# A change to a kernel

A Trainium2 kernel in raw Bass. Each change is traced through the code before it is run; then its result is given, and at the end why.

## The inputs

The reference program's inputs, by name, type and shape:

~~~text
L0_attn_x: float32 [4, 2048, 256]
L0_attn_Wq: float32 [256, 256]
L0_attn_Wk: float32 [256, 256]
L0_attn_Wv: float32 [256, 256]
L0_attn_Wb: float32 [16, 256]
L0_attn_Wo: float32 [256, 256]
L0_attn_conv_q: float32 [256, 4]
L0_attn_conv_k: float32 [256, 4]
L0_attn_conv_v: float32 [256, 4]
L0_attn_o_norm_w: float32 [16]
L0_ffn_gate_w: float32 [32, 256]
L0_ffn_gate_bias: float32 [32]
L0_ffn_expert_gate: float32 [32, 128, 256]
L0_ffn_expert_up: float32 [32, 128, 256]
L0_ffn_expert_down: float32 [32, 256, 128]
L0_ffn_shared_gate: float32 [256, 256]
L0_ffn_shared_up: float32 [256, 256]
L0_ffn_shared_down: float32 [256, 256]
L1_attn_A_log: float32 [16]
L1_attn_B: float32 [16, 256]
L1_attn_C: float32 [256, 16]
L1_attn_D: float32 [256]
L1_attn_W_delta: float32 [256, 256]
L1_attn_b_delta: float32 [256]
L1_ffn_weight: float32 [256, 256]
L1_ffn_bias: float32 [256]
~~~

## The kernel

This version passes the check below. Parts that the changes do not touch are left out, as marked.

~~~python
import concourse.bass as bass
from concourse import mybir
from contextlib import ExitStack
import itertools
B, D, H, HD = 4, 256, 16, 16
P = 128
G = D // P
TB = 128
CH = 32
NC = TB // CH
N = B * TB
KC = 4
# ... lines 13 to 20 left out
ROW = D + 3 * TOPK
# ... lines 22 to 36 left out
        bank = banks[turn % len(banks)]
# ... lines 38 to 42 left out
        bank, use = self.place[name, i]
# ... lines 44 to 46 left out
        bank, use = self.place[name, i]
# ... lines 48 to 54 left out
    def wait(self, engine, back=0):
# ... lines 56 to 64 left out
def stages(j, NB):
    on = {s: j + ahead for s, ahead in (("A", 2), ("B", 1), ("C", 0), ("P", -1)) if 0 <= j + ahead < NB}
    if "P" in on and on["P"] + 1 in (NB * 11 // 16, NB):
        on["H"] = int(on["P"] + 1 == NB)
    return on
def network_kernel(nc, x, wproj, wo, wdelta, wb_state, wgate, wc_state, wshared, wexp, wquant, sel,
# ... lines 71 to 121 left out
    with ExitStack() as ctx:
# ... lines 123 to 129 left out
        identity = sb("identity", [P, P])
# ... lines 131 to 168 left out
        zeros = sb("zeros", [P, 2 * ROW])
# ... lines 170 to 173 left out
        w_proj = sb1("w_proj", [P, G, 4, D])
# ... lines 175 to 185 left out
        a_c = sb1("a_c", [P, CH, 2 * H])
        tu = sb1("tu", [P, 2, CH, CH])
        tmp = sb1("tmp", [P, 2 * 240])
        tt = sb1("tt", [P, 2, CH, 2 * H])
        pt = sb1("pt", [P, 2, NC, H, CH])
# ... lines 191 to 208 left out
        before = sb1("before", [P, P])
# ... lines 210 to 214 left out
        o_rs = sb1("o_rs", [P, NC * H])
        xT1 = sb1("xT1", [P, G, N])
        stats, mv, std, off = ({ph: sb1(f"{name}_{ph}", [P, NC] + tail) for ph in ("pre", "route")}
# ... lines 218 to 267 left out
        for ph in ("tail", "quant"):
            for room, name, tail in ((stats, "stats", [6]), (mv, "mv", [2]), (std, "std", []), (off, "off", [])):
                room[ph] = sb(f"{name}_{ph}", [P, NC] + tail)
        ps = ctx.enter_context(nc.psum_tensor("ps", [P, 8, 512], F32))
        ST, AP, RU, QP = 3, 4, 6, 7
# ... lines 273 to 280 left out
        s_var, s_ln, s_std, s_off, s_xn = ({ph: sem(f"{name}_{ph}") for ph in PHASES}
# ... lines 282 to 286 left out
        s_ready = sem("s_ready")
        s_wqr = sem("s_wqr")
        s_hist = sem("s_hist")
        s_conv = sem("s_conv")
        s_silu = sem("s_silu")
        s_sq = sem("s_sq")
        s_n2s = sem("s_n2s")
        s_nln = sem("s_nln")
        s_norm = sem("s_norm")
        s_kn = sem("s_kn")
        s_prod = sem("s_prod")
        s_nq = sem("s_nq")
        s_kne = sem("s_kne")
        s_ap = sem("s_ap")
        s_apf = sem("s_apf")
        s_tt = sem("s_tt")
        s_r = sem("s_r")
        s_qs = sem("s_qs")
        s_kt = sem("s_kt")
        s_bv = sem("s_bv")
        s_oT = sem("s_oT")
        s_rev = sem("s_rev")
        s_tr = sem("s_tr")
        s_uev = sem("s_uev")
        s_ku = sem("s_ku")
        s_pu = sem("s_pu")
        s_sev = sem("s_sev")
        s_oev = sem("s_oev")
        s_osq = sem("s_osq")
        s_ored = sem("s_ored")
        s_oln = sem("s_oln")
        s_orn = sem("s_orn")
        s_on = sem("s_on")
        s_took = sem("s_took")
        s_idx = sem("s_idx")
        s_diag = sem("s_diag")
        s_route = sem("s_route")
        s_x1 = sem("s_x1")
        s_scat = [sem(f"s_scat{n}") for n in range(UNDER)]
        s_dA, s_dB, s_dP, s_dT = (sem(f"s_d{n}") for n in "ABPT")
        s_tabf = sem("s_tabf")
        s_tab = sem("s_tab")
        s_ztab = sem("s_ztab")
        s_zero = sem("s_zero")
        s_ends = [sem(f"s_ends{h}") for h in range(HALVES)]
        s_xt = [sem(f"s_xt{n}") for n in range(NX)]
        s_wr = [sem(f"s_wr{n}") for n in range(NW)]
        s_2s = sem("s_2s")
        s_ys = [sem(f"s_ys{n}") for n in range(NY)]
        s_yg = [sem(f"s_yg{n}") for n in range(NG)]
        s_comb = sem("s_comb")
        s_spi = sem("s_spi")
        s_sp = sem("s_sp")
        s_da = sem("s_da")
        s_hs = sem("s_hs")
        s_store = [sem(f"s_store{n}") for n in range(2)]
        s_d3, s_dq, s_dR = sem("s_d3"), sem("s_dq"), sem("s_dR")
        constants = ((identity[:], ident), (a_log[:], alog),
                     (o_norm[:], onorm), (w_proj[:], wproj), (conv_w[:], convw), (ones_head[:], heads),
                     (w_o[:], wo), (w_gate[:], wgate), (gbias_row[:], gbrow), (lower_tri[:], lower),
                     (w_shared[:], wshared), (bias_row[:, 0:D], brow[0:1, :]),
                     (bias_row[:, D:2 * D], brow[0:1, :]),
                     (ones_mean[:], mean), (b_delta[:], bdelta))
        later = ((qa0.rearrange("p (o d) -> p o d", d=D), wquant), (w_delta[:], wdelta), (w_bs[:], wb_state), (d_diag[:].rearrange("p k d -> p (k d)"), drow))
        later += tuple((w_cs[32 * b:32 * b + 32, :], wc_state[32 * b:32 * b + 32, b * D:(b + 1) * D])
                           for b in range(B))
        ALL_CONST = 16 * len(constants)
        ALL_LATER = 16 * len(later)
        CHUNKS = NC * NB
        SENT = NC * TOPK
        def scattered(engine, n):
            for m in range(UNDER):
                engine.wait_ge(s_scat[m], 16 * ((n + UNDER - 1 - m) // UNDER))
        block = ctx.enter_context(nc.Block())
        def quad(b):
            return slice(32 * b, 32 * b + 32)
        def by_quadrant(dram, sbuf):
            for b in range(B):
                yield dram[b].rearrange("(c t) d -> t c d", t=CH), sbuf[quad(b)]
        @block.tensor
# ... lines 367 to 373 stand in the diff
                    pe.wait_ge(s_xe[bank], use)
                return bank
            def done(last, bank):
                last.then_inc(s_xf[bank], 1)
            banks, tile_banks = (0, 1, 2), TILE_BANKS
            def turn_rows(name, i, src, *gs):
                for g in gs or range(G):
                    bank = into(f"{name}{g}", i)
                    for c in range(NC):
                        last = pe.transpose(ps[:, bank, c * P:(c + 1) * P], src[:, c, g * P:(g + 1) * P],
                                            identity[:])
                    done(last, bank)
            def pairs(i, c):
                pe.wait_ge(s_kne, 2 * (i + 1))
                pe.wait_ge(s_nq, i + 1)
                pe.wait_ge(s_apf, NC * i + c)
                for b in range(B):
                    for e in range(2):
                        for g in range(G):
                            at = slice(b * TB + c * CH, b * TB + (c + 1) * CH)
                            for q in range(4):
                                last = pe.matmul(ps[quad(q), AP + g, b * 128 + e * 64:b * 128 + e * 64 + 64],
                                                 kne[quad(q), e, g, at], nq[quad(q), i % 2, :, g, at],
                                                 start=True, stop=True)
                last.then_inc(s_ap, 1)
            def from_state(j, c):
                n = NC * j + c
                pe.wait_ge(s_nq, j + 1)
                pe.wait_ge(s_sev, n + 1)
                if n:
                    pe.wait_ge(s_uev, n)
                    pe.wait_ge(s_oev, n)
                for kind, bank in ((0, RU), (1, QP)):
                    for g in range(G):
                        for b in range(B):
                            for q in range(4):
                                last = pe.matmul(ps[quad(q), bank, 32 * (4 * g + b):32 * (4 * g + b) + 32],
                                                 nq[quad(q), j % 2, kind, g, b * TB + c * CH:b * TB + (c + 1) * CH],
                                                 s_sb[quad(q), g, b, :], start=kind == 0 or (g == 0 and b == 0),
                                                 stop=kind == 0, skip_group_check=kind == 1)
# ... lines 414 to 419 stand in the diff
                pe.wait_ge(s_tt, 2 * j + c // 2 + 1)
                for u in range(H):
                    for q in range(4):
# ... lines 423 to 428 stand in the diff
                pe.wait_ge(s_uev, n + 1)
                pe.wait_ge(s_kt, j + 1)
                for g in range(G):
                    for b in range(B):
                        for q in range(4):
                            last = pe.matmul(ps[quad(q), ST, 32 * (4 * g + b):32 * (4 * g + b) + 32],
                                             kt[quad(q), j % 2, g, b, c, :],
                                             u_sb[quad(q), 32 * (4 * g + b):32 * (4 * g + b) + 32],
                                             start=False, stop=True, skip_group_check=True)
                last.then_inc(s_ku, 1)
            def to_output(j, c):
                n = NC * j + c
                pe.wait_ge(s_uev, n + 1)
                pe.wait_ge(s_apf, n + 1)
                for u in range(H):
                    for q in range(4):
# ... lines 445 to 450 stand in the diff
                turn_rows("XT", i, xn, g)
            def project(i, *ns):
                for n in ns:
                    w, g = n // G, n % G
                    ring.emptied(pe, "XT0", i)
                    ring.emptied(pe, "XT1", i)
                    bank = into(f"PROJ{n}", i)
                    for k in range(G):
                        last = pe.matmul(ps[:, bank, :], w_proj[:, k, w, g * P:(g + 1) * P], xT[:, k, :],
                                         start=k == 0, stop=k == G - 1)
                    done(last, bank)
            def norms(i, *ns):
                for n in ns:
                    bank = into(f"NORM{n}", i)
                    pe.wait_ge(s_sq, 4 * i + n + 1)
                    done(pe.matmul(ps[:, bank, :], ones_head[:], sq[:, n, :], start=True, stop=True), bank)
            def attention(p, *ms):
                pe.wait_ge(s_oT, p + 1)
                for m in ms:
                    bank = into(f"WO{m}", p)
                    for c in (2 * m, 2 * m + 1):
                        for k in range(G):
                            last = pe.matmul(ps[:, bank, (c % 2) * D:(c % 2 + 1) * D], oT[:, k, c * P:(c + 1) * P],
                                             w_o[:, k, :], start=k == 0, stop=k == G - 1)
                    done(last, bank)
            def route_turn(p, g):
                pe.wait_ge(s_xn["route"], p + 1)
                turn_rows("RT", p, xn_r[:, p % NR, :, 0:D], g)
            def logits(p):
                bank = into("LG", p)
                ring.emptied(pe, "RT0", p)
                ring.emptied(pe, "RT1", p)
                for c in range(NC):
                    for k in range(G):
                        last = pe.matmul(ps[:, bank, c * E:(c + 1) * E], xT1[:, k, c * P:(c + 1) * P],
                                         w_gate[:, k, :], start=k == 0, stop=k == G - 1)
                done(last, bank)
            def shared_up(p, name, part, n):
                ring.emptied(pe, "RT0", p)
                ring.emptied(pe, "RT1", p)
                bank = into(f"{name}{n}", p)
                for k in range(G):
                    at = part * G * EI + k * EI
                    last = pe.matmul(ps[:, bank, :], w_shared[:, n, at:at + EI], xT1[:, k, :],
                                     start=k == 0, stop=k == G - 1)
                done(last, bank)
            def shared_down(p):
                ring.emptied(pe, "SU0", p)
                ring.emptied(pe, "SU1", p)
                for m in range(2):
                    bank = into(f"SD{m}", p)
                    for c in (2 * m, 2 * m + 1):
                        for n in range(SHARED):
                            last = pe.matmul(ps[:, bank, (c % 2) * D:(c % 2 + 1) * D], h_s[:, n, c * P:(c + 1) * P],
                                             w_shared[:, n, 2 * G * EI:], start=n == 0, stop=n == SHARED - 1)
                            if c == 2 * m + 1 and n == SHARED - 1:
                                done(last, bank)
                            yield
            def ranks(p):
                pe.wait_ge(s_took, p + 1)
                bank = into("RK", p)
                pe.matmul(ps[:, bank, 0:NC * E], before[:], took[:].rearrange("p c e -> p (c e)"),
                          start=True, stop=False)
                done(pe.matmul(ps[:, bank, 0:NC * E], ones_all[:], macc[:, 0:NC, :].rearrange("p c e -> p (c e)"),
                               start=False, stop=True), bank)
            def tables(h):
                bank = into("CN", h)
                done(pe.matmul(ps[:, bank, 0:E], ones_all[:], macc[:, NC, :], start=True, stop=True), bank)
                if h:
                    slots(2)
                pe.wait_ge(s_tabf, h + 1)
                bank = into("TB", h)
                done(pe.transpose(ps[0:8, bank, 0:P], tab_f[:].rearrange("p w q -> p (w q)"), identity[:]), bank)
                pe.wait_ge(s_diag, h + 1)
                bank = into("BC", h)
                done(pe.matmul(ps[:, bank, 0:NQ * P], ones_all[:], diag[:].rearrange("p q n -> p (q n)"),
                               start=True, stop=True), bank)
            for j in range(-2, NB):
                on = stages(j, NB)
                a, b_, p = on.get("A"), on.get("B"), on.get("P")
# ... lines 531 to 536 stand in the diff
                for _ in down:
                    pass
                if C:
                    solved(j, 0)
                if Bs:
                    pairs(b_, 1)
                if Ps:
                    attention(p, 0)
                    attention(p, 1)
                if Bs:
                    pairs(b_, 2)
                if C:
                    to_state(j, 0)
                if A:
                    input_turn(a, 0)
                    input_turn(a, 1)
                if Bs:
                    pairs(b_, 3)
                if Ps:
                    route_turn(p, 1)
                if A:
                    project(a, 2)
                if C:
                    to_output(j, 0)
                if A:
                    project(a, 3)
                if C:
                    from_state(j, 1)
                if A:
                    project(a, 0)
                    project(a, 5)
                if Ps:
                    route_turn(p, 0)
                if A:
                    project(a, 1)
                if C:
                    solved(j, 1)
                if Ps:
                    shared_up(p, "SG", 0, 0)
                if C:
                    to_state(j, 1)
                if Ps:
                    shared_up(p, "SU", 1, 0)
                if C:
                    to_output(j, 1)
                if A:
                    project(a, 7)
                    project(a, 4)
                if Ps:
                    shared_up(p, "SG", 0, 1)
                if C:
                    from_state(j, 2)
                if Ps:
                    logits(p)
                    shared_up(p, "SU", 1, 1)
                if C:
                    solved(j, 2)
                if A:
                    project(a, 6)
                if C:
                    to_state(j, 2)
                    to_output(j, 2)
                if A:
                    norms(a, 0)
                if C:
                    from_state(j, 3)
                if A:
                    norms(a, 1)
                    norms(a, 3)
                    norms(a, 2)
                if C:
                    solved(j, 3)
# ... lines 609 to 614 stand in the diff
                    tables(on["H"])
            def turn_tile(t):
                pe.wait_ge(s_xt[t % NX], 16 * (t // NX + 1))
                bank = into("T", t)
                for k in range(G):
                    for r in range(parts(t)):
                        last = pe.transpose(ps[:, bank, k * TILE + r * P:k * TILE + (r + 1) * P],
                                            xt[:, t % NX, r, k * P:(k + 1) * P], identity[:])
                done(last, bank)
            def up_tile(t):
                w = weights_of[t]
                pe.wait_ge(s_wr[w % NW], 16 * (w // NW + 1))
                ring.emptied(pe, "T", t)
                bank = into("GU", t)
                wide = parts(t) * P
                for half in range(2):
                    for k in range(G):
                        at = half * G * EI + k * EI
                        last = pe.matmul(ps[:, bank, half * TILE:half * TILE + wide], wr[:, w % NW, at:at + EI],
                                         xT2[:, t % NH, k, 0:wide], start=k == 0, stop=k == G - 1)
                done(last, bank)
            def down_tile(t):
                ring.emptied(pe, "GU", t)
                bank = into("YT", t)
                for r in range(parts(t)):
                    last = pe.matmul(ps[:, bank, r * D:(r + 1) * D], h2[:, t % NH, r * P:(r + 1) * P],
                                     wr[:, weights_of[t] % NW, 2 * G * EI:], start=True, stop=True)
                done(last, bank)
            def slots(n):
                for _ in range(n):
                    t = next(tiles, None)
                    if t is None:
                        return
                    if t < NT:
                        up_tile(t)
                    if t >= LAG:
                        down_tile(t - LAG)
                    if t + LEAD < NT:
                        turn_tile(t + LEAD)
            p = NB - 1
            pe.wait_ge(s_sev, CHUNKS + 1)
            pe.wait_ge(s_apf, CHUNKS)
            pe.wait_ge(s_uev, CHUNKS)
            pe.wait_ge(s_oev, CHUNKS)
            tiles = iter(range(NT + LAG))
            for _ in shared_down(p - 1):
                pass
            for t in range(LEAD):
                turn_tile(t)
            slots(2)
            attention(p, 0)
            attention(p, 1)
            slots(3)
            route_turn(p, 1)
            route_turn(p, 0)
            slots(1)
            shared_up(p, "SG", 0, 0)
            shared_up(p, "SU", 1, 0)
            shared_up(p, "SG", 0, 1)
            logits(p)
            shared_up(p, "SU", 1, 1)
            slots(4)
            ranks(p)
            for _ in shared_down(p):
                pass
            slots(4)
            tables(1)
            tile_banks = ALONE_BANKS
            slots(NTH[0] - EARLY)
            tile_banks = TILE_BANKS
            def delta_turns(i):
                pe.wait_ge(s_xn["tail"], i + 1)
                turn_rows("XT3", i, xa)
            def deltas(i):
                ring.emptied(pe, "XT30", i)
                ring.emptied(pe, "XT31", i)
                for g in range(G):
                    bank = into(f"DP{g}", i)
                    for k in range(G):
                        last = pe.matmul(ps[:, bank, :], w_delta[:, k, g * P:(g + 1) * P], xT3[:, k, :],
# ... lines 695 to 717 left out
            def quant_rows(i, *ms):
                for m in ms:
                    bank = into(f"QO{m}", i)
                    pe.matmul(ps[:, bank, :], ones_all[0:1, :], bias_row[0:1, :], start=True, stop=False,
                              skip_group_check=True)
# ... lines 723 to 727 left out
                    for c in (2 * m, 2 * m + 1):
                        for k in range(G):
                            last = pe.matmul(ps[:, bank, (c % 2) * D:(c % 2 + 1) * D],
                                             quantT[:, k, c * P:(c + 1) * P], w_quant[:, k, :],
                                             start=False, stop=True, skip_group_check=True)
                    done(last, bank)
            def skips(i):
                for m in range(2):
                    bank = into(f"Y{m}", i)
                    for c in (2 * m, 2 * m + 1):
                        for k in range(G):
                            at = (c % 2) * D + k * P
                            pe.matmul(ps[:, bank, at:at + P], xT3[:, k, c * P:(c + 1) * P], d_diag[:, k, :],
                                      start=c % 2 == 0 and k == 0, stop=False, skip_group_check=True)
            def outputs(i):
                pe.wait_ge(s_hs, i + 1)
                for m in range(2):
                    bank = ring.place[f"Y{m}", i][0]
                    for c in (2 * m, 2 * m + 1):
                        for b in range(B):
                            last = pe.matmul(ps[quad(b), bank, (c % 2) * D:(c % 2 + 1) * D],
                                             hs[quad(b), c * CH:(c + 1) * CH], w_cs[quad(b), :],
                                             start=False, stop=True, skip_group_check=True)
                    done(last, bank)
            pe.wait_ge(s_wqr, 1)
            for g in range(G):
                bank = into(f"WQ{g}", 0)
                for n in range(G):
                    last = pe.transpose(ps[:, bank, n * P:(n + 1) * P],
                                        qa0[:, n * D + g * P:n * D + (g + 1) * P], identity[:])
# ... lines 758 to 797 left out
        def _(sp):
# ... lines 799 to 819 left out
            for h in range(HALVES):
                sp.dma_start(xs[h][E * CAP:E * CAP + TILE, :].rearrange("(p r) d -> p (r d)", r=2), zeros[:])\
                    .then_inc(s_zero, 16)
            def clear_end(h, e):
                sp.wait_ge(s_ztab, h + 1)
                at = sp.value_load(ztab[0:1, h, e:e + 1], min_val=0, max_val=ROWS - TILE)
                sp.dma_start(xs[h][bass.ds(at, P), :], zeros[:, 0:ROW]).then_inc(s_ends[h], 16)
# ... lines 827 to 864 left out
            def slots(n):
                for _ in range(n):
# ... lines 867 to 928 left out
        def _(pool):
# ... lines 930 to 961 left out
            for j in range(2, NB):
                for w, (products, begun, room) in enumerate(wide_products(j)):
# ... lines 964 to 966 left out
                    for _ in range(room):
# ... lines 968 to 986 left out
        def _(act):
# ... lines 988 to 1026 left out
            def new_rows(j, c):
# ... lines 1028 to 1031 left out
                nc.scalar.activation(o[:, j % 2, :, c].rearrange("p g b m -> p g (b m)"),
                                     ps[:, QP, 0:D].rearrange("p (g n) -> p g n", g=G), ACT.Copy).then_inc(s_oev, 1)
            def new_values(j, c):
# ... lines 1035 to 1039 left out
                nc.scalar.activation(u_sb[:], ps[:, RU, D:2 * D], ACT.Copy).then_inc(s_uev, 1)
# ... lines 1041 to 1206 left out
            def slots(n):
                for _ in range(n):
# ... lines 1209 to 1312 left out
        def _(dve):
# ... lines 1314 to 1378 left out
            V.memset(zeros[:], 0.0).then_inc(s_init, 1)
# ... lines 1380 to 1397 left out
            sI.did(V.tensor_reduce(eye[:], identity[:].rearrange("p (q t) -> p t q", t=CH), AX.X, ALU.add))
            sI.did(V.tensor_reduce(s_mask[:], ones_head[:].rearrange("p (q t) -> p t q", t=2 * HD), AX.X, ALU.add))
            sI.did(V.tensor_tensor_scan(upto[:], ones_all[:], identity[:], zero_col[:], ALU.mult, ALU.add))
# ... lines 1401 to 1404 left out
            sI.did(V.tensor_tensor(before[:], upto[:], identity[:], ALU.subtract))
# ... lines 1406 to 1484 left out
            def pair_tiles(i, c):
# ... lines 1486 to 1491 left out
                sB.did(V.tensor_tensor(a_c[:, :, (c % 2) * H:(c % 2 + 1) * H],
                                       got[:, :, 0, :].rearrange("p u t -> p t u"),
                                       m_strict[:].unsqueeze(2).broadcast_to([P, CH, H]), ALU.mult))
                V.tensor_tensor(pt[:, i % 2, c], got[:, :, 1, :], m_incl[:].unsqueeze(1).broadcast_to([P, H, CH]),
# ... lines 1496 to 1520 left out
            def right_side(j, c):
# ... lines 1522 to 1524 left out
                V.tensor_tensor(r_sb[:].rearrange("p (n m) -> p n m", m=2 * HD),
                                ps[:, RU, 0:D].rearrange("p (n m) -> p n m", m=2 * HD),
                                bv[:, j % 2, :, :, c, :].rearrange("p g b m -> p (g b) m"), ALU.add).then_inc(s_rev, 1)
            def new_state(j, c):
# ... lines 1529 to 1531 left out
                V.tensor_tensor(s_sb[:].rearrange("p g b m -> p (g b) m"),
                                ps[:, ST, 0:D].rearrange("p (n m) -> p n m", m=2 * HD),
# ... lines 1534 to 1538 left out
            def head_norm(p):
# ... lines 1540 to 1542 left out
                V.tensor_tensor(rows, rows, o_rs[:].unsqueeze(2).broadcast_to([P, NC * H, HD]), ALU.mult)\
# ... lines 1544 to 1657 left out
            def tables(h):
# ... lines 1659 to 1728 left out
                V.tensor_tensor(diag[:], identity[:].unsqueeze(1).broadcast_to([P, NQ, P]),
# ... lines 1730 to 1757 left out
            for j in range(-2, NB):
# ... lines 1759 to 1842 left out
                if "H" in on:
                    tables(on["H"])
# ... lines 1845 to 1872 left out
            def slots(n):
                for _ in range(n):
# ... lines 1875 to 1905 left out
            for p in range(NB):
                if p == NB - 1:
                    dve.wait_ge(s_later, ALL_LATER)
                    V.tensor_tensor(d_diag[:], d_diag[:], identity[:].unsqueeze(1).broadcast_to([P, G, P]), ALU.mult)\
# ... lines 1910 to 2006 left out
def kernel(**inputs):
# ... lines 2008 to 2018 left out
    ct = np.zeros((B, 32, B, D), np.float32)
# ... lines 2020 to 2062 left out
~~~

## The check

Each version is built for the chip and then run in the instruction-level simulator with its race detector on. The run must end, and the outputs must be finite and agree with the reference within bounds. A version can fail by a data race, a semaphore race, a deadlock, NaN or inf, wrong values, a read of memory that it has not written, or a refusal by the build. The simulator fills memory that was never written with NaN and refuses most reads of bytes that still belong to an earlier tile.

## Change 1, to the kernel above

~~~diff
--- before.py
+++ after.py
@@ -367,7 +367,7 @@
         def _(pe):
             pe.wait_ge(s_const, ALL_CONST)
             pe.wait_ge(s_ready, 1)
-            pe.matmul(ps[:, ST, 0:D], identity[:], zeros[:, 0:D], start=True, stop=True)
+            pe.matmul(ps[:, ST, :], identity[:], zeros[:, 0:2 * D], start=True, stop=True)
             def into(name, i):
                 bank, use = ring.take(name, i, tile_banks.get(name, banks))
                 if use:
@@ -414,6 +414,10 @@
                     if kind == 0:
                         last.then_inc(s_r, 1)
                 last.then_inc(s_qs, 1)
+            def keep_busy(n):
+                for _ in range(n):
+                    pe.matmul(ps[:, ST, D:2 * D], identity[:], w_proj[:, 0, 0, :], start=False, stop=True,
+                              skip_group_check=True)
             def solved(j, c):
                 n = NC * j + c
                 pe.wait_ge(s_rev, n + 1)
@@ -423,6 +427,8 @@
                         last = pe.matmul(ps[quad(q), RU, D + u * HD:D + (u + 1) * HD],
                                          tt[quad(q), c // 2, :, (c % 2) * H + u],
                                          r_sb[quad(q), u * HD:(u + 1) * HD], start=True, stop=True)
+                    if u == H // 2:
+                        keep_busy(1)
                 last.then_inc(s_tr, 1)
             def to_state(j, c):
                 n = NC * j + c
@@ -445,6 +451,8 @@
                         last = pe.matmul(ps[quad(q), QP, u * HD:(u + 1) * HD], pt[quad(q), j % 2, c, u, :],
                                          u_sb[quad(q), u * HD:(u + 1) * HD], start=False, stop=True,
                                          skip_group_check=True)
+                    if u == H // 2:
+                        keep_busy(1)
                 last.then_inc(s_pu, 1)
             def input_turn(i, g):
                 pe.wait_ge(s_xn["pre"], i + 1)
@@ -531,6 +539,7 @@
                 A, Bs, C, Ps = a is not None, b_ is not None, "C" in on, p is not None
                 down = shared_down(j - 2) if j >= 2 else iter(())
                 if C:
+                    keep_busy(3)
                     from_state(j, 0)
                 if Bs:
                     pairs(b_, 0)
@@ -609,6 +618,7 @@
                 if Ps:
                     ranks(p)
                 if C:
+                    keep_busy(2)
                     to_output(j, 3)
                     to_state(j, 3)
                 if "H" in on:
~~~

### Trace

1. Hunks in order.
- Hunk 1: the opening matmul widens from `ps[:, ST, 0:D]` to `ps[:, ST, :]` and reads `zeros[:, 0:2 * D]`. ST is bank 3.
- Hunk 2: new `keep_busy(n)`, n matmuls of `identity[:]` by `w_proj[:, 0, 0, :]` into `ps[:, ST, D:2 * D]`, `start=False`, no wait, no increment.
- Hunk 3: `keep_busy(1)` in `solved` after u = 8, among the RU writes before `s_tr`.
- Hunk 4: `keep_busy(1)` in `to_output` after u = 8, among the QP writes before `s_pu`.
- Hunk 5: `keep_busy(3)` before `from_state(j, 0)`.
- Hunk 6: `keep_busy(2)` before `to_output(j, 3)`.

2. Hunk 1, shapes. The output is 512 fp32 columns, one 2 KiB bank. `zeros` is `[P, 2 * ROW]` with `ROW = D + 3 * TOPK`, so it has more than 512 columns and the read is in bounds. `V.memset(zeros[:], 0.0)` writes the whole tensor before use if `s_ready` follows it; the increment of `s_ready` is left out, and the wait `pe.wait_ge(s_ready, 1)` covers the wider read as it covered the narrower one, since a single instruction writes both.

3. Hunk 2, operands. `identity` and `w_proj` are both in `constants`, loaded before `pe.wait_ge(s_const, ALL_CONST)`. `w_proj[:, 0, 0, :]` is 128 by 256, equal to columns 256 to 511. The pair `w_proj` and `identity` carries no printed dtype; both helpers `sb` and `sb1` are left out. `w_proj` stays live through the j loop, since `project` reads it there, and `keep_busy` runs only inside that loop.

4. Does `start=False` accumulate on unwritten PSUM? Hunk 1 writes zeros over all of bank 3 with `start=True`, which sets the written-bits of columns 256 to 511. No `start=True` to ST is printed in the loop, so `to_state` keeps its bits in columns 0 to 255. The filler runs 3 + 4 + 4 + 2 = 13 times per j, a finite sum of weights, and `new_state` reads only `ps[:, ST, 0:D]`. Values stay untouched.

5. Who else uses bank 3 in the loop? DVE's `new_state(j, c)` reads `ps[:, ST, 0:D]` on all 128 partitions. It follows `s_ku` from `to_state`, and by its name and the counts `s_sev` signals its end: `from_state` waits `s_sev >= n + 1`, and the close waits `CHUNKS + 1`, one initial increment plus one per chunk. Its wait and increment lines are left out. The Trainium skill, page "PSUM — Partial Sum Buffer", states that a TensorE write and a VectorE read in the same bank and quadrant collide even at disjoint columns. The filler writes all four quadrants. So each filler must lie outside the span from `s_ku` of chunk n to `s_sev >= n + 2`.

6. Hunk 3, j = 0. `solved(0, 0)` follows `from_state(0, 0)` (n = 0, `s_sev >= 1`) and precedes `to_state(0, 0)`. `solved(0, 1)` follows `from_state(0, 1)`, whose wait `s_sev >= 2` means `new_state(0, 0)` has ended. For chunk n generally, `s_sev >= n + 1` closes this place.

7. Hunk 4, j = 0, c = 0. The order is `to_state(0, 0)`, which ends in `last.then_inc(s_ku, 1)`, then other work, then `to_output(0, 0)`, then `from_state(0, 1)`. `to_output` waits on `s_uev >= 1` and `s_apf >= 1`. `s_uev` comes from ScalarE before `to_state`, `s_apf` belongs to the pair tiles. Neither is `s_sev >= 2`. Could the work between order it? At c = 2 none is printed: `to_state(j, 2)` is directly followed by `to_output(j, 2)`. DVE's read of bank 3 starts on `s_ku`, and the filler arrives 36 small matmuls later with only waits already met or unrelated. The write and the read are unordered, for n = 2, 6 and every c = 2. At c = 3 `to_output` precedes `to_state`, and `from_state(j, 3)` has closed the earlier read.

8. Hunk 5. At j = 0 no state read is outstanding by the printed PE code. At j = 1, `to_state(0, 3)` ends the previous trip with `s_ku` at 4. `keep_busy(3)` is then issued before `from_state(1, 0)` waits `s_sev >= 5`. Apart from `tables` when "H" is on, nothing lies between, so `new_state(0, 3)` reads bank 3 while three matmuls write it. This second conflict repeats up to j = NB - 1.

9. Hunk 6 follows `from_state(j, 3)` with `s_sev >= 4j + 4` and precedes `to_state(j, 3)`, so it is ordered. The `last` variable is not reassigned by `keep_busy`, so `s_tr` and `s_pu` counts are unchanged and no deadlock arises.

10. Weighing. Shapes, written-bits and counts close. Fillers in `to_output` for c = 0 to 2 and before `from_state(j, 0)` write bank 3 with no wait on `s_sev`, against DVE's read in `new_state`. The byte ranges are disjoint, so the failure rests on the bank rule. The forecast is a PSUM bank conflict, met first in trip j = 0 at `to_output`, at the latest at c = 2 or at `keep_busy(3)` of j = 1.

Verdict before the run: it fails with a data race (chance of passing: 17 in 100).

### Result

The version failed with a data race.

~~~text
PsumBankConflict: PSUM bank conflict (core 0): PE WRITE(ps) and the earlier DVE READ(ps) both use PSUM bank 3, partitions 0-31, and nothing orders them: the earlier instruction is DVE instruction #210 and engine PE is only synchronized with DVE instructions through #209.
Prior Instruction I-50450 : DVE TensorTensor wait:S[s_qs]>=1 out=[dt.float32@s_sb_set:[[256, 128], [1, 256]]] in=[dt.float32@ps_set+1536:[[4096, 128], [1, 256]], dt.float32@s_mask_set:[[32, 128], [0, 8], [1, 32]]] op=AluOpType.mult  update:S[s_sev]++1
Current Instruction I-941 :  PE Matmult out=[dt.float32@ps_set+1792:[[4096, 128], [1, 256]]] in=[dt.float32@w_proj_set:[[2048, 128], [1, 256]], dt.float32@identity_set:[[128, 128], [1, 128]]] start_tensor_calc=False stop_tensor_calc=True tile_size=(128, 128) tile_position=(0, 0) 
~~~

## Trying a fix

Steps 7 and 8 found it: PE I-941 is the filler in `to_output`, writing ST columns 256 to 511 (+1792); DVE #210 is `new_state` reading +1536, unordered because PE has seen only #209. Both unguarded fillers move where `s_sev` is already awaited and `s_ku` not yet sent.

~~~diff
--- before.py
+++ after.py
@@ -435,4 +435,5 @@
                 pe.wait_ge(s_uev, n + 1)
                 pe.wait_ge(s_kt, j + 1)
+                keep_busy(1)
                 for g in range(G):
                     for b in range(B):
@@ -452,6 +453,4 @@
                                          u_sb[quad(q), u * HD:(u + 1) * HD], start=False, stop=True,
                                          skip_group_check=True)
-                    if u == H // 2:
-                        keep_busy(1)
                 last.then_inc(s_pu, 1)
             def input_turn(i, g):
@@ -540,6 +539,6 @@
                 down = shared_down(j - 2) if j >= 2 else iter(())
                 if C:
+                    from_state(j, 0)
                     keep_busy(3)
-                    from_state(j, 0)
                 if Bs:
                     pairs(b_, 0)
~~~

Every filler now follows `from_state`, which waits for `s_sev >= n + 1`, and precedes the last matmul of `to_state`, which sends `s_ku`. No wait or count is added, so no deadlock can arise from the patch. The remaining risk is `w_proj`: `project` stops at j = NB - 3, yet the filler reads it through NB - 1, and left-out code may reuse its bytes earlier. That risk is moderate. Chance of passing: 77 in 100.

The patched version passed the check.

The pass confirms the patched order: each filler into bank 3 lies after a `from_state` wait on `s_sev` and before that chunk's `s_ku`. The patched version was not run on a chip. The patch cures the fault and adds no wait. It keeps all 13 fillers of a trip and gives up only their places inside `to_output` and ahead of `from_state(j, 0)`'s waits. Moving `keep_busy(3)` was not tested alone. The simulator raised nothing about `w_proj`.

## Why change 1 failed

The Trainium skill, page "PSUM — Partial Sum Buffer", gives the rule: two engines may not use one bank and quadrant unordered, even at disjoint columns. Before the change, the only PE writes to bank 3 printed in the loop were those of `to_state`, behind the `s_sev` wait in `from_state`. A chip would be harmed whenever the two overlap in time: that page reports status 1004 and mostly wrong data for the colliding reader, here the state `s_sb`.

The trace in hindsight. The forecast of failure was right. Steps 5 and 7 decided it: the bank rule, then the filler in `to_output` with no wait on `s_sev`.

Step 3 gives a false reason: `project` does not read `w_proj` throughout the j loop. `stages` drops "A" once j + 2 reaches NB, so the last two trips run fillers without it. The patched version passed with those reads in place. The dtype that step 3 left open is settled by the message: `w_proj` and `identity` are both float32.

Step 5 rested on left-out lines of `new_state`. The message confirms that it increments `s_sev` and shows a wait on `s_qs`; the wait on `s_ku` stays inferred. Step 7 left c = 0 open and argued c = 2; the message points to c = 0. Step 2 rested on the unprinted increment of `s_ready`.

The conflict of step 8 was never shown by a run of its own, since the patched version moved both fillers at once. Its repetition is not shown for the trip after `tables`, where PE has waited on `s_tabf` and `s_diag`, whose increments are left out. Step 10 also counts c = 1 of `to_output`, which the trace does not argue. The printed code bears it out at j = 0: "P" is off there, so `to_output(0, 1)` directly follows `to_state(0, 1)`. In trips with "P", `shared_up` lies between, and what its waits order is left out.

To carry over. When a filler matmul is aimed at unused columns of a PSUM bank, list the other engines' accesses to the same bank and quadrants and check at every call site that each is ordered against the filler. Either PE has already waited, directly or through another engine, for the access to end, or the access waits, in the same way, for an increment on the filler or on a later matmul or drain of PE. Disjoint columns in the same bank and quadrant give no protection.
